# A change to a kernel

A Trainium2 kernel in raw Bass. Each change is traced through the code before it is run; then its result is given, and at the end why.

## The inputs

From the reference program:

~~~python
kernel_name = 'mk_prb_d1_jaxref_r8_9cd6d6'
~~~

The reference program's inputs, by name, type and shape:

~~~text
L0_attn_x: float32 [32, 256, 128]
L0_attn_W_x: float32 [256, 128]
L0_attn_b_x: float32 [256]
L0_attn_W_g: float32 [256, 128]
L0_attn_b_g: float32 [256]
L0_attn_conv_w: float32 [256, 1, 3]
L0_attn_conv_b: float32 [256]
L0_attn_A_raw: float32 [256, 16]
L0_attn_B_ssm: float32 [256, 16]
L0_attn_C_ssm: float32 [256, 16]
L0_attn_W_dt: float32 [256, 128]
L0_attn_b_dt: float32 [256]
L0_attn_W_out: float32 [128, 256]
L0_attn_b_out: float32 [128]
L0_attn_ln_g: float32 [128]
L0_attn_ln_b: float32 [128]
L0_ffn_W1: float32 [8, 128, 512]
L0_ffn_b1: float32 [8, 512]
L0_ffn_W2: float32 [8, 512, 128]
L0_ffn_b2: float32 [8, 128]
~~~

## The kernel

This version passes the check below. Parts that the changes do not touch are left out, as marked.

~~~python
from contextlib import ExitStack
import concourse.bass as bass
from concourse import mybir
ALU = mybir.AluOpType
ACT = mybir.ActivationFunctionType
AX_X = mybir.AxisListType.X
F32 = mybir.dt.float32
F32R = mybir.dt.float32r
BF16 = mybir.dt.bfloat16
I32 = mybir.dt.int32
U32 = mybir.dt.uint32
P = 128
Q = 32
NQ = P // Q
FT = 256
EPS = 1e-5
SOFT = 20.0
DT_MIN, DT_MAX = 0.001, 2.0
ROUND = 12582912.0
def ssm_moe_layer(nc, x, W_x, b_x, W_g, b_g, conv_w, conv_b, A_raw, B_ssm, C_ssm, W_dt, b_dt,
                  W_out, b_out, ln_g, ln_b, W1, b1, W2, b2, out):
    B, L, D = x.shape
    H, S = A_raw.shape
    E, _, DFF = W1.shape
    assert D == P and H % P == 0 and DFF % P == 0 and L % P == 0
    NTOK = B * L
    NT = NTOK // P
    HB = H // P
    KB = DFF // P
    NC = L // Q
    BC = B * NC
    CH = 512
    NCH = NTOK // CH
    TPC = CH // P
    NG = P // NQ
    NPAIR = HB * NG // 2
    PPB = NG // 2
    MAXT = (NTOK + E * (FT - 1)) // FT
    ROWS = (MAXT + 3) * FT
    PIECES = [0, NT // 8, NT // 2, NT]
    QT = len(PIECES) - 1
    NACT = [6, 12, 23]
    XT8 = NT // 8
    GB = 4
    NGATE = B // GB
    FH = FT // P
    CUT = [0, 4, 6, 8, 10, 12, 14, 16]
    NF = len(CUT) - 1
    NYP = 8
    NLOW = 3
    with ExitStack() as ctx:
        def sb(name, shape, dt=F32):
            return ctx.enter_context(nc.sbuf_tensor(name, shape, dt))
        def sem(name):
            return ctx.enter_context(nc.semaphore(name))
        xs_dram = nc.dram_tensor("sorted_tokens", [ROWS, D], F32).ap()
        ys_dram = nc.dram_tensor("sorted_outputs", [ROWS, D], F32).ap()
        xn_dram = nc.dram_tensor("normalised_tokens", [NTOK, D], F32).ap()
        RA = sb("RA", [P, NTOK])
        RB = sb("RB", [P, HB, NTOK])
        RC = sb("RC", [P, HB, NTOK])
        XN = RA[:, :].rearrange("p (t d) -> p t d", d=D)
        UT = [RA[:, :].rearrange("p (g c) -> p g c", g=NG), RC[:, 0, :].rearrange("p (g c) -> p g c", g=NG)]
        YT = [RC[:, 1, :], RA[:, :]]
        YW = [a.rearrange("p (r c w) -> p r c w", r=PPB, w=2) for a in (RA[:, :], RC[:, 0, :])]
        INTRA = RB[:, 0, 0:NTOK // 2].rearrange("p (g m) -> p g m", m=2 * Q)
        NGRP = HB * NG
        INJ = RB[:, 1, 0:NGRP * NQ * S].rearrange("p (g m) -> p g m", m=NQ * S)
        READ = RB[:, 1, NGRP * NQ * S:NGRP * NQ * S + NPAIR * P].rearrange("p (r m) -> p r m", m=P)
        RR = sb("RR", [P, 7 * CH], F32R)
        NSLOT = 4
        iot = sb("iot", [P, 2 + E])
        tile1, tile256, e64 = iot[:, 0:1], iot[:, 1:2], iot[:, 2:2 + E]
        need = sb("need", [P, 1], I32)
        needr = sb("needr", [1, MAXT + 3], I32)
        xh = [RR[:, s * CH:(s + 1) * CH] for s in range(2)]
        xl = [RR[:, (2 + s) * CH:(3 + s) * CH] for s in range(2)]
        PW = RR[:, 4 * CH:4 * CH + 2 * 3 * HB * P].rearrange("p (v j m) -> p v j m", v=2, m=P)
        W1h = [RR[:, o * DFF:(o + 1) * DFF] for o in (0, 1, 4)]
        W1l = [RR[:, o * DFF:(o + 1) * DFF] for o in (2, 3, 5)]
        XT = sb("XT", [P, 2 * FT], F32R)
        XTF = sb("XTF", [P, 2 * FT])
        NTT = MAXT + 3
        TEXP = 25
        assert TEXP < NTOK // FT
        AR = sb("AR", [P, 11 * CH])
        ZERO = AR[:, 0:2 * CH]
        mb = [AR[:, (2 + s) * CH:(3 + s) * CH] for s in range(2)]
        eb = [AR[:, (4 + s) * CH:(5 + s) * CH] for s in range(2)]
        junk = AR[:, 6 * CH:7 * CH]
        W2S = [AR[:, s * DFF:(s + 1) * DFF].rearrange("p (k d) -> p k d", k=KB) for s in range(3)]
        RAWX = sb("RAWX", [P, DFF])
        W1RAW = [AR[:, 3 * CH:4 * CH], AR[:, 9 * CH:10 * CH], AR[:, 10 * CH:11 * CH], RAWX[:, :]]
        def raw_slot(k):
            return k + 1 if k < 2 else 0 if k % 2 == 0 else 3
        def raw_loads(k):
            return sum(raw_slot(j) == raw_slot(k) for j in range(k + 1))
        HID = [AR[:, (4 + 2 * n) * CH:(6 + 2 * n) * CH].rearrange("p (k t) -> p k t", k=KB) for n in range(2)]
        XSIN = sb("XSIN", [P, 2 * FT])
        YSB = AR[:, 8 * CH:9 * CH]
        TG = AR[:, 9 * CH:11 * CH]
        identity = sb("identity", [P, P])
        vrows = sb("vrows", [8 + E * KB, P])
        VC = sb("VC", [P, 8 + E * KB])
# ... lines 105 to 110 left out
        b2s = sb("b2s", [P, 3, D])
        b2p = sb("b2p", [P, D])
# ... lines 113 to 129 left out
        sumt = sb("sumt", [P, 1])
# ... lines 131 to 145 left out
        VG = (1, 3, 11, 12, 13, 15)
        VX = (0, 1, 2, 3)
        def scaled(g):
            by_v = sum(v <= g for v in VG)
            return g + 1 - by_v, by_v
        NREST = 20
# ... lines 152 to 155 left out
        def carve(region, n, dt=F32):
            a = region[:, o[0]:o[0] + n]
            o[0] += n
            return a if dt == F32 else a.bitcast(dt)
        RC1 = RC[:, 1, :]
        WRAW = carve(RC1, (3 * HB + HB) * D).rearrange("p (j d) -> p j d", d=D)
        WT = carve(RC1, 3 * HB * P)
        WOP = carve(RC1, HB * P).rearrange("p (b h) -> p b h", b=HB)
        ST = carve(RC1, NT * 6).rearrange("p (t k) -> p t k", k=6)
# ... lines 165 to 167 left out
        OH = carve(RC1, E * NT // 2, BF16)
        PI = carve(RC1, E * NT)
        PA = carve(RC1, E * NT)
        ONE = carve(RC1, E * NT)
        NUL = carve(RC1, P // 2, BF16)
        ONEB = carve(RC1, P // 2, BF16)
# ... lines 174 to 179 left out
        EX = carve(RC1, NS2).rearrange("p (b s j) -> p b s j", b=HB, s=S)
        ER = carve(RC1, HB * S * Q).rearrange("p (b s j) -> p b s j", b=HB, s=S)
        KP = carve(RC1, HB * (2 * Q - 1)).rearrange("p (b j) -> p b j", b=HB)
        TA = carve(RC1, HB * (Q + 1) * Q)
        TB = carve(RC1, HB * (Q + 1) * Q)
        D0 = [AR[:, 0:2 * BC], RAWX[:, :]]
        SX = [AR[:, 2 * (n + 1) * BC:2 * (n + 2) * BC] for n in range(2)]
        NDUO = NPAIR // 2
        DPB = PPB // 2
        TB8 = 8
        NB8 = NT // TB8
        TC = TB8 * D
        def batch(region, k):
            return region[:, k * TC:(k + 1) * TC].rearrange("p (t d) -> p t d", d=D)
        NAR = NB8 // 2
        GA = [batch(AR[:, 3 * CH:], n) for n in range(NAR)] + [batch(RB[:, 0, NTOK // 2:], n) for n in range(NB8 - NAR)]
        TH = NTOK // 4
        VV = [batch(RB[:, 1, o4:], k) for o4 in (0, 2 * TH, TH, 3 * TH) for k in range(2)]
        assert NB8 == 8 and NG * P == NTOK // 2 and NG * NQ * S == NTOK // 4 and PPB * P == NTOK // 4
        PS = ctx.enter_context(nc.psum_tensor("PS", [P, 8, 512], F32))
        ps = [PS[:, n, :] for n in range(8)]
        XB = [batch(RC[:, 1, :], NB8 - NAR + n) for n in range(NAR)] + [batch(RB[:, 0, :], n) for n in range(NB8 - NAR)]
        def strip(k, w, ab):
            n = 2 * w + ab if k == 0 else 3 - (2 * w + ab)
            return slice(Q * n, Q * (n + 1))
        def vpsum(t):
            return ps[(t // 4) % 8][:, (t % 4) * D:(t % 4 + 1) * D]
        def vv(t):
            return VV[t // TB8][:, t % TB8, :]
# ... lines 209 to 223 left out
        s_step2 = sem("sync_steps")
# ... lines 225 to 233 left out
        s_wh = sem("weights_high_ready")
        s_wl = sem("weights_low_ready")
# ... lines 236 to 241 left out
        s_wr = sem("weights_copied")
# ... lines 243 to 256 left out
        s_pr = [[sem(f"projected_{n}_{hb}") for hb in range(HB)] for n in ("dt", "u", "g")]
        s_min = [sem(f"clamped_ready_{hb}") for hb in range(HB)]
        s_sumx = sem("x_summed")
        s_sumv = sem("dt_input_summed")
# ... lines 261 to 265 left out
        s_sig = sem("gate_piece_ready")
# ... lines 267 to 275 left out
        s_b2 = sem("b2_pair_ready")
# ... lines 277 to 284 left out
        s_yad = sem("expert_bias_added")
        s_yst = sem("expert_output_stored")
# ... lines 287 to 306 left out
        ys_v = ys_dram.rearrange("(t h p) d -> t p h d", h=FH, p=P)
        xs_z = xs_dram.rearrange("(p r) d -> p (r d)", p=P)
        ZR = 2 * CH // D
        XSR = ROWS // P
        NZ = -(-XSR // ZR)
        YR = (ROWS - NTOK) // P
        NY = -(-YR // ZR)
# ... lines 314 to 323 left out
        NSMALL = len(small)
        def slot(i):
            return bass.ds((i & 1) * FT, FT)
        def tile_of(region, i):
            return region[:, slot(i)].rearrange("p (h d) -> p h d", h=FH)
        def gate_cols(n):
            return slice(n * GB * L, (n + 1) * GB * L)
        def expert_bounds(eng):
            eng.wait_ge(s_bnd, 1)
            return [0, *nc.values_load_multi_w_load_instructions(tsi[0:1, :], engines=(eng.engine,), min_val=1, max_val=MAXT)[1]]
        block = ctx.enter_context(nc.Block())
        @block.sync
        def _(sp):
            sp.sem_inc(s_yst, 32)
            for q in range(8):
                sp.dma_start(XN[:, q * XT8:(q + 1) * XT8, :], x_v[:, q * XT8:(q + 1) * XT8, :]).then_inc(s_x[q], 16)
            for dst, src in small:
                sp.dma_start(dst, src, allow_slow_non_contiguous=True).then_inc(s_small, 16)
            sp.wait_ge(s_zero, 1)
            for n in range(NZ):
# ... lines 344 to 349 left out
            for k in range(2):
                sp.dma_start(W1RAW[raw_slot(k)], W1[k]).then_inc(s_w1[raw_slot(k)], 16)
            sp.wait_ge(s_nrm, QT)
            sp.wait_ge(s_nra, QT)
            def store_xn(c):
                if c >= 2:
                    sp.wait_ge(s_xt[c % 2], c // 2)
                sp.dma_start(xn_v[:, c * TPC:(c + 1) * TPC, :], XN[:, c * TPC:(c + 1) * TPC, :]).then_inc(s_xnd, 16)
            def load_w1(k):
                sp.dma_start(W1RAW[raw_slot(k)], W1[k % E]).then_inc(s_w1[raw_slot(k)], 16)
            def load_w2(k):
                sp.dma_start(W2S[k % 3], W2[k % E].rearrange("(k p) d -> p k d", p=P)).then_inc(s_w2[k % 3], 16)
                sp.dma_start(b2s[:, k % 3, :], b2[k % E:k % E + 1, :].broadcast_to([P, D])).then_inc(s_w2[k % 3], 16)
# ... lines 363 to 365 left out
            sp.wait_ge(s_need, 1)
            sp.dma_start(needr[:, :], need[0:MAXT + 3, 0:1], allow_slow_non_contiguous=True).then_inc(s_needr, 16)
            for c in range(6, 12):
                store_xn(c)
            sp.wait_ge(s_needr, 16)
            def wait_rows(i):
                sp.wait_ge(s_ready, sp.value_load(needr[0:1, i], min_val=1, max_val=NT))
            def load_tile(t):
                for q in range(NQ):
                    part = xs_v[q][t] if isinstance(t, int) else xs_v[q][bass.ds(t, 1)].rearrange("o b k a -> b (o k) a")
                    sp.dma_start(XSIN[Q * q:Q * q + Q, slot(t)].rearrange("p (k a) -> p k a", a=Q), part).then_inc(s_xs, 16)
            wait_rows(slice(0, 1))
            load_tile(0)
            sp.wait_ge(s_fill, 16 * NZ)
            sp.wait_ge(s_fily, 16 * NY)
            for s in range(2):
                load_w2(s)
            wait_rows(slice(1, 2))
            sp.wait_ge(s_xs, 16 * NQ)
            load_tile(1)
            for c in range(12, NCH):
                store_xn(c)
            sp.wait_ge(s_tt, 1)
            wait_rows(slice(2, 3))
            sp.wait_ge(s_xs, 2 * 16 * NQ)
            load_tile(2)
# ... lines 392 to 397 left out
            for g in range(E):
# ... lines 399 to 403 left out
                    load_w1(g + 3)
                if 1 <= g < E - 1:
                    sp.wait_ge(s_m2, bounds[g])
                    load_w2(g + 2)
                with sp.Fori(bounds[g], bounds[g + 1]) as i:
                    sp.wait_ge(s_xs, i * (16 * NQ) + 3 * 16 * NQ)
                    sp.sem_inc(s_step2, 1)
                    sp.wait_ge(s_tt, i + 2)
                    sp.sem_inc(s_step2, 1)
                    wait_rows(bass.ds(i + 3, 1))
                    sp.sem_inc(s_step2, 1)
                    load_tile(i + 3)
                    sp.wait_ge(s_yad, i + 1)
                    sp.sem_inc(s_step2, 1)
                    sp.wait_ge(s_yst, i * 16 + 32)
                    sp.sem_inc(s_step2, 1)
                    sp.dma_start(ys_v[bass.ds(i, 1)].rearrange("o p h d -> p (o h) d"), tile_of(YSB, i)).then_inc(s_yst, 16)
            def load_x(n):
                sp.dma_start(XB[n], x_v[:, n * TB8:(n + 1) * TB8, :]).then_inc(s_xg[n], 16)
            def load_xn(n):
                sp.dma_start(VV[n], xn_v[:, n * TB8:(n + 1) * TB8, :]).then_inc(s_xr[n], 16)
            sp.wait_ge(s_xs, bounds[E] * (16 * NQ) + 3 * 16 * NQ)
            sp.sem_inc(s_step2, 1)
            sp.wait_ge(s_tt, bounds[E] + 3)
            sp.sem_inc(s_xs, 16 * NQ * (NTT - NTOK // FT - 3))
            sp.wait_ge(s_m2, bounds[E])
            sp.sem_inc(s_step2, 1)
            sp.wait_ge(s_yst, bounds[E] * 16 + 32)
            sp.sem_inc(s_step2, 1)
            sp.wait_ge(s_mat, 1)
            for n in range(NAR):
# ... lines 435 to 454 left out
        def _(pool):
# ... lines 456 to 478 left out
            for q in range(QT):
# ... lines 480 to 483 left out
                ins.then_inc(s_nrm, 1)
                if q == 0:
                    pool.wait_ge(s_wr, 2)
                    pool.wait_ge(s_wh, 2)
                    nc.gpsimd.tensor_tensor(PW[:, 1, :, :].rearrange("p j m -> p (j m)"), WT,
                                            PW[:, 0, :, :].rearrange("p j m -> p (j m)").bitcast(F32), ALU.subtract).then_inc(s_wl, 1)
            bounds = expert_bounds(pool)
            pool.wait_ge(s_nrm, QT)
            pool.wait_ge(s_nra, QT)
            pool.wait_ge(s_pos, 1)
            pool.wait_ge(s_fill, 16 * NZ)
            for t in range(NT + NSLOT):
# ... lines 496 to 498 left out
                if t < NT:
                    group = 15 * t // 8 + 3
                    if group < 6 * (NCH - 1):
                        c, part = divmod(group, 6)
                        pool.wait_ge(s_pr[part // 2][part % 2], c + 1)
                    else:
                        for n in range(2):
# ... lines 506 to 509 left out
            def low_part(i):
                pool.wait_ge(s_xtr, i + 1)
                nc.gpsimd.tensor_tensor(XT[:, FT:2 * FT], XTF[:, slot(i)], XT[:, 0:FT].bitcast(F32), ALU.subtract
                                        ).then_inc(s_xlo, 1)
            for g in range(E):
# ... lines 515 to 519 left out
                pool.wait_ge(s_w2[g % 3], 32 * (g // 3 + 1))
                pool.wait_ge(s_w2[(g + 1) % 3], 32 * ((g + 1) // 3 + 1))
                if g >= 1:
                    pool.wait_ge(s_yad, bounds[g])
                nc.gpsimd.tensor_tensor(b2p[:, :], b2s[:, g % 3, :], b2s[:, (g + 1) % 3, :], ALU.add).then_inc(s_b2, 1)
                pool.wait_ge(s_b2, 3 * g + 1)
                nc.gpsimd.tensor_scalar(b2p[:, :], b2p[:, :], 0.5, 0.0, ALU.mult, ALU.add).then_inc(s_b2, 1)
                pool.wait_ge(s_b2, 3 * g + 2)
                pool.wait_ge(s_small, 16 * NSMALL)
                nc.gpsimd.tensor_tensor(b2p[:, :], b2p[:, :], lnb[:, :], ALU.add).then_inc(s_b2, 1)
                pool.wait_ge(s_b2, 3 * g + 3)
                with pool.Fori(bounds[g], bounds[g + 1]) as i:
                    pool.wait_ge(s_ysb, i + 2)
                    nc.gpsimd.tensor_tensor(tile_of(YSB, i), tile_of(YSB, i), b2p[:, :].rearrange("p (o d) -> p o d", o=1).broadcast_to([P, FH, D]),
                                            ALU.add).then_inc(s_yad, 1)
                    with pool.If(i >= NLOW - 2):
                        with pool.If(i < bounds[E] - 1):
                            low_part(i + 2)
            pool.wait_ge(s_m2, bounds[E])
            pool.sem_inc(s_step, 1)
            pool.wait_ge(s_tt, bounds[E] + 3)
            pool.sem_inc(s_xlo, NTT - NTOK // FT)
            pool.wait_ge(s_yst, bounds[E] * 16 + 32)
            pool.sem_inc(s_step, 1)
            pool.wait_ge(s_mat, 1)
            early = 9 * NPAIR // 8
# ... lines 546 to 557 left out
        def _(act):
# ... lines 559 to 564 left out
            def quarter(q):
                act.wait_ge(s_lnv, q + 1)
                c = slice(PIECES[q], PIECES[q + 1])
                nc.scalar.activation(lt[5][:, c], lt[1][:, c], ACT.Ln, bias=epst).then_inc(s_act, 1)
                act.wait_ge(s_act, q + 1)
                nc.scalar.activation(rstd[:, c], lt[5][:, c], ACT.Exp, scale=-0.5).then_inc(s_lny, 1)
            def high(s, i):
                act.wait_ge(s_xt[s], i + 1)
                if not isinstance(i, int) or i:
                    act.wait_ge(s_pr[2][HB - 1], i * 2 + (s - 1))
                nc.scalar.activation(xh[s], ps[s], ACT.Copy, accum_out=sumx[:, bass.ds(i * 2 + s, 1)]).then_inc(s_hi[s], 1)
            def normalise(q):
                act.wait_ge(s_nmr, q + 1)
                for t in range(PIECES[q + 1] - NACT[q], PIECES[q + 1]):
                    ins = nc.scalar.activation(XN[:, t, :], XN[:, t, :], ACT.Identity, scale=rstd[:, t:t + 1],
                                               bias=nmr[:, t:t + 1])
                ins.then_inc(s_nra, 1)
            def weights():
                act.wait_ge(s_wt, 4 * HB)
                PWH = PW[:, 0, :, :].rearrange("p j m -> p (j m)")
                for b, n in ((0, 4 * P), (1, 2 * P)):
                    w = slice(b * 4 * P, b * 4 * P + n)
                    nc.scalar.activation(WT[:, w], ps[b][:, 0:n], ACT.Copy).then_inc(s_wr, 1)
                    nc.scalar.activation(PWH[:, w], ps[b][:, 0:n], ACT.Copy).then_inc(s_wh, 1)
                nc.scalar.activation(WoT[:, :, :].rearrange("p b d -> p (b d)"), ps[3][:, 2 * P:4 * P], ACT.Copy).then_inc(s_wo, 1)
            for q in range(QT):
                quarter(q)
                if q == QT - 1:
                    act.wait_ge(s_vt, 1)
                    nc.scalar.activation(VC[:, :], ps[2][:, 0:8 + E * KB], ACT.Copy).then_inc(s_vc, 1)
                    high(0, 0)
                    high(1, 0)
# ... lines 597 to 599 left out
            def gate_input(c):
                for hb in range(HB):
                    act.wait_ge(s_pr[2][hb], c + 1)
                    nc.scalar.activation(RC[:, hb, bass.ds(c * CH, CH)], ps[6 + hb], ACT.Identity,
                                         bias=bg[:, hb:hb + 1]).then_inc(s_ge[hb], 1)
            def softplus(c):
                for hb in range(HB):
                    act.wait_ge(s_min[hb], c + 1)
                    nc.scalar.activation(eb[hb], mb[hb], ACT.Exp).then_inc(s_exp[hb], 1)
                    act.wait_ge(s_exp[hb], c + 1)
                    nc.scalar.activation(eb[hb], eb[hb], ACT.Ln, bias=1.0, accum_out=acc1[:, hb, bass.ds(c, 1)]
                                         ).then_inc(s_ln[hb], 1)
# ... lines 612 to 634 left out
            act.wait_ge(s_w1[raw_slot(0)], 16)
            nc.scalar.activation(W1h[0], W1RAW[raw_slot(0)], ACT.Copy).then_inc(s_wsh, 1)
            act.wait_ge(s_tt, 1)
            nc.scalar.activation(XT[:, 0:FT], XTF[:, 0:FT], ACT.Copy).then_inc(s_xtr, 1)
            softplus(NCH - 1)
            gate_input(NCH - 1)
            nc.scalar.preload_act_table_set("exp_and_others")
            NPIECE = HB * NGATE
            RCF = RC[:, :, :].rearrange("p b t -> p (b t)")
            def gate_piece(n):
                z = RCF[:, bass.ds(n * (GB * L), GB * L)]
                nc.scalar.activation(z, z, ACT.Tanh, scale=0.5).then_inc(s_sig, 1)
            def place_tile(i):
                act.wait_ge(s_tt, i + 1)
                act.wait_ge(s_xlo, i)
                nc.scalar.activation(XT[:, 0:FT], XTF[:, slot(i)], ACT.Copy).then_inc(s_xtr, 1)
            for hb in range(HB):
                act.wait_ge(s_ge[hb], NCH)
                act.wait_ge(s_ln[hb], NCH)
            for g in range(E):
# ... lines 655 to 663 left out
                with act.Fori(bounds[g], bounds[g + 1]) as i:
# ... lines 665 to 679 left out
                    act.wait_ge(s_m2, i + 1)
                    act.wait_ge(s_yst, i * 16 + 16)
                    for h in range(FH):
                        ins = nc.scalar.activation(YSB[:, bass.ds((i & 1) * FT + h * D, D)], ps[5 + h][:, 0:D], ACT.Copy, scale=0.5)
                    ins.then_inc(s_ysb, 1)
            def decay(q):
                if q >= 2:
                    act.wait_ge(s_scan, q - 1)
                for k in range(2):
                    r = 2 * q + k
                    nc.scalar.activation(D0[q % 2][:, k * BC:(k + 1) * BC], cmask[:, :], ACT.Identity,
                                         scale=A32[:, r:r + 1]).then_inc(s_d0, 1)
            nc.scalar.preload_act_table_set("natural_log_exp_and_others")
            act.wait_ge(s_mat, 1)
# ... lines 694 to 702 left out
            def scale_groups(k):
                act.wait_ge(s_fr, k + 1)
                for g in range(CUT[k], CUT[k + 1]):
                    if g in VG:
                        continue
                    for t in range(4 * g, 4 * g + 4):
                        j = t - 4 * CUT[k]
                        ins = nc.scalar.activation(vv(t), vv(t) if g in VX else vpsum(t), ACT.Copy, scale=fs[k % 3][3][:, j:j + 1])
                    ins.then_inc(s_fn, 1)
# ... lines 712 to 732 left out
        def _(dve):
            count = [0]
            def link(ins):
                count[0] += 1
                ins.then_inc(s_dve, 1)
                dve.wait_ge(s_dve, count[0])
            V = nc.vector
# ... lines 740 to 750 left out
            def refine(v, y, a, b_):
                link(V.tensor_tensor(a, y, y, ALU.mult))
                link(V.tensor_tensor(b_, a, v, ALU.mult))
                link(V.tensor_scalar(a, b_, -0.5, 1.5, ALU.mult, ALU.add))
                link(V.tensor_tensor(y, y, a, ALU.mult))
            def variance(st, m, v, t1, t2):
                V.tensor_tensor(m, st[:, :, 1], st[:, :, 4], ALU.add)
                V.tensor_tensor(t1, st[:, :, 1], st[:, :, 4], ALU.subtract)
                link(V.tensor_tensor(v, st[:, :, 2], st[:, :, 5], ALU.add))
                link(V.scalar_tensor_tensor(t2, t1, 0.25, t1, ALU.mult, ALU.mult))
                V.tensor_scalar(m, m, 0.5, None, ALU.mult)
                link(V.scalar_tensor_tensor(t1, v, 1.0 / D, t2, ALU.mult, ALU.add))
# ... lines 763 to 779 left out
            def decay_inputs():
                one2, oneS = (ONE[:, 0:n].rearrange("p (b k) -> p b k", b=HB) for n in (HB, HB * S))
                dve.wait_ge(s_small, 16 * NSMALL)
                V.scalar_tensor_tensor(sv[:, :, :], Araw[:, :, :], SOFT, oneS, ALU.min, ALU.mult).then_inc(s_asp, 1)
                link(V.scalar_tensor_tensor(sv2[:, :, :], Araw[:, :, :], SOFT, oneS, ALU.subtract, ALU.mult))
                V.scalar_tensor_tensor(sv2[:, :, :], sv2[:, :, :], 0.0, oneS, ALU.max, ALU.mult)
                V.tensor_scalar(cwn[:, :, 1:2], cw[:, :, 1:2], -0.5, 0.5, ALU.mult, ALU.add)
                for k in (0, 2):
                    V.scalar_tensor_tensor(cwn[:, :, k:k + 1], cw[:, :, k:k + 1], -0.5, one2, ALU.mult, ALU.mult)
# ... lines 789 to 821 left out
            def low(s, i):
                dve.wait_ge(s_hi[s], i + 1)
                V.tensor_tensor(xl[s], ps[s], xh[s].bitcast(F32), ALU.subtract).then_inc(s_lo[s], 1)
# ... lines 825 to 845 left out
            def clamp(c, hb):
                dve.wait_ge(s_pr[0][hb], c + 1)
                if not isinstance(c, int) or c:
                    dve.wait_ge(s_exp[hb], c)
                V.scalar_tensor_tensor(mb[hb], ps[2 + hb], bdt[:, hb:hb + 1], softc.broadcast_to([P, CH]), ALU.add, ALU.min,
                                       accum_out=acc2[:, hb, bass.ds(c, 1)]).then_inc(s_min[hb], 1)
            def split_low(k):
                dve.wait_ge(s_wsh, k + 1)
                V.tensor_tensor(W1l[k % 3], W1RAW[raw_slot(k)], W1h[k % 3].bitcast(F32), ALU.subtract).then_inc(s_ws, 1)
            def split_weights(k):
                dve.wait_ge(s_w1[raw_slot(k)], 16 * raw_loads(k))
                V.tensor_copy(W1h[k % 3], W1RAW[raw_slot(k)]).then_inc(s_wsh, 1)
                split_low(k)
            def low_tile(i):
                dve.wait_ge(s_xtr, i + 1)
                V.tensor_tensor(XT[:, FT:2 * FT], XTF[:, slot(i)], XT[:, 0:FT].bitcast(F32), ALU.subtract
                                ).then_inc(s_xlo, 1)
            done = [0]
            def tiles_to(n):
                for i in range(done[0], min(n, NTT)):
                    dve.wait_ge(s_xs, 16 * NQ * (i + 1))
                    if i >= 2:
                        dve.wait_ge(s_xlo, i - 1)
                        dve.wait_ge(s_tt, i - 1)
                    V.transpose(XTF[:, slot(i)].rearrange("p (k b) -> p k b", b=Q),
                                XSIN[:, slot(i)].rearrange("p (k a) -> p k a", a=Q)).then_inc(s_tt, 1)
                    done[0] = i + 1
# ... lines 873 to 915 left out
            step(1, NCH // 2 - 1, last=True)
            dve.wait_ge(s_pr[2][HB - 1], NCH)
            split_weights(1)
            tiles_to(3)
            for hb in range(HB):
                dve.wait_ge(s_ue[hb], NCH)
            dve.wait_ge(s_ws, 2)
            def ahead(j):
                return (14 * j + 102) // 29
            for hb in range(HB):
                for n in range(NGATE):
                    c = gate_cols(n)
                    u, z = RB[:, hb, c], RC[:, hb, c]
                    u3 = u.rearrange("p (b l) -> p b l", l=L)
                    t3 = TG.rearrange("p (b l) -> p b l", l=L)
                    link(V.tensor_scalar(TG, u, cwn[:, hb, 1:2], cbn[:, hb:hb + 1], ALU.mult, ALU.add))
                    link(V.scalar_tensor_tensor(t3[:, :, 1:L], u3[:, :, 0:L - 1], cwn[:, hb, 0:1], t3[:, :, 1:L],
                                                ALU.mult, ALU.add))
                    link(V.scalar_tensor_tensor(t3[:, :, 0:L - 1], u3[:, :, 1:L], cwn[:, hb, 2:3], t3[:, :, 0:L - 1],
                                                ALU.mult, ALU.add))
                    third = 3 * (hb * NGATE + n)
                    if hb == 0 and n == 0:
                        low_tile(1)
                        tiles_to(4)
                        split_weights(2)
                    tiles_to(ahead(third + 1))
                    dve.wait_ge(s_sig, hb * NGATE + n + 1)
                    link(V.scalar_tensor_tensor(TG, z, 1.0, TG, ALU.subtract, ALU.mult))
                    if hb == 0 and n == 0:
                        low_tile(2)
                    link(V.tensor_tensor(z, u, TG, ALU.add))
                    tiles_to(ahead(third + 2))
                    if hb == 0 and n == 0:
                        dve.wait_ge(s_ready, NT)
                        dve.wait_ge(s_xnd, 16 * NCH)
                        dve.wait_ge(s_xt[0], NCH // 2)
                        dve.wait_ge(s_xt[1], NCH // 2)
                    w = GB * NC
                    link(V.transpose(UT[hb][:, :, n * w:(n + 1) * w].rearrange("p g c -> p c g"),
                                     z.rearrange("p (c i) -> p c i", i=Q)))
                    tiles_to(ahead(third + 3))
            for hb in range(HB):
                dve.wait_ge(s_min[hb], NCH)
                dve.wait_ge(s_ln[hb], NCH)
# ... lines 960 to 1012 left out
            KT = TA[:, 0:HB * Q * S].rearrange("p (b j s) -> p b j s", b=HB, s=S)
# ... lines 1014 to 1020 left out
            TO = TA[:, 0:HB * Q * Q].rearrange("p (b i j) -> p b i j", b=HB, j=Q)
            TT = TB[:, 0:HB * Q * Q].rearrange("p (b g i) -> p b g i", b=HB, i=Q)
# ... lines 1023 to 1036 left out
            IE = TA[:, 0:HB * S * Q].rearrange("p (b s j) -> p b s j", b=HB, s=S)
            IT = TB[:, 0:HB * S * Q].rearrange("p (b g s) -> p b g s", b=HB, s=S)
# ... lines 1039 to 1051 left out
            RD = TA.rearrange("p (b i x) -> p b i x", b=HB, x=Q)
# ... lines 1053 to 1084 left out
            def y_piece(hb, n):
                if n == 0:
                    dve.wait_ge(s_yev, (hb + 1) * PPB)
                if hb == 0 and n >= NB8 - NAR:
                    dve.wait_ge(s_xb, n - (NB8 - NAR) + 1)
                w = BC // NYP
                V.transpose(YT[hb][:, n * w * Q:(n + 1) * w * Q].rearrange("p (c i) -> p c i", i=Q),
                            YW[hb][:, :, n * w:(n + 1) * w, :].rearrange("p r c w -> p c r w")).then_inc(s_ytr, 1)
            def add_x(n):
                dve.wait_ge(s_gat[n], 16 * TB8)
                dve.wait_ge(s_xg[n], 16)
                V.tensor_tensor(GA[n], GA[n], XB[n], ALU.add).then_inc(s_xb, 1)
            XQ = (DPB - 3, DPB, DPB + 4, DPB + 7)
# ... lines 1098 to 1113 left out
            def scale_batch(k):
                w = 4 * (CUT[k + 1] - CUT[k])
                sq, a, _, y, b_ = (f[:, 0:w] for f in fs[k % 3])
                dve.wait_ge(s_fy, k + 1)
                link(V.tensor_tensor(a, y, y, ALU.mult))
                link(V.scalar_tensor_tensor(b_, sq, EPS * D, a, ALU.add, ALU.mult))
                link(V.scalar_tensor_tensor(a, b_, -0.5 / D, c15.broadcast_to([P, w]), ALU.mult, ALU.add))
                V.tensor_tensor(y, y, a, ALU.mult).then_inc(s_fr, 1)
            def add_residual(g):
                z = VV[g // 2][:, 4 * (g % 2):4 * (g % 2) + 4, :].rearrange("p t d -> p (t d)")
                dve.wait_ge(s_po, g + 1)
                dve.wait_ge(s_xr[g // 2], 16)
                V.tensor_tensor(z, z, ps[g % 8], ALU.add).then_inc(s_zx, 1)
            def scale_gain(g):
                k = max(j for j in range(NF) if CUT[j] <= g)
                dve.wait_ge(s_fr, k + 1)
                for t in range(4 * g, 4 * g + 4):
                    j = t - 4 * CUT[k]
                    ins = V.scalar_tensor_tensor(vv(t), vv(t) if g in VX else vpsum(t), fs[k % 3][3][:, j:j + 1], lng[:, :], ALU.mult, ALU.mult)
                ins.then_inc(s_fp, 1)
            def by_scalar(n):
                return [g for g in (2 * n, 2 * n + 1) if g not in VG]
            def gain(n):
                w = 4 * len(by_scalar(n))
                dve.wait_ge(s_fn, scaled(by_scalar(n)[-1])[0])
                part = VV[n][:, 0:w, :]
                V.tensor_tensor(part, part, lng[:, :].rearrange("p (o d) -> p o d", o=1).broadcast_to([P, w, D]), ALU.mult
                                ).then_inc(s_fg, 1)
            def add_base(n):
                dve.wait_ge(s_fg, sum(len(by_scalar(m)) > 0 for m in range(n + 1)))
                dve.wait_ge(s_fp, scaled(2 * n + 1)[1])
                dve.wait_ge(s_xb, n + 1)
                V.tensor_tensor(VV[n], VV[n], GA[n], ALU.add).then_inc(s_fo, 1)
# ... lines 1147 to 1197 left out
        def _(pe):
            T = nc.tensor
# ... lines 1200 to 1208 left out
            R = 8 + E * KB
            T.transpose(ps[2][:, 0:R], vrows[:, :], identity[0:R, 0:R]).then_inc(s_vt, 1)
            def transpose_chunk(s, i):
                t0 = (i * 2 + s) * TPC
                q = sum(t0 >= b for b in PIECES[1:])
                pe.wait_ge(s_nrm, q + 1)
                pe.wait_ge(s_nra, q + 1)
                if i:
                    pe.wait_ge(s_lo[s], i)
                for t in range(TPC):
                    ins = T.transpose(ps[s][:, t * P:(t + 1) * P], XN[:, t0 + t, :], identity[:, :])
                ins.then_inc(s_xt[s], 1)
            pe.wait_ge(s_wh, 2)
            transpose_chunk(0, 0)
            transpose_chunk(1, 0)
            pe.wait_ge(s_oh, 1)
            T.matmul(ps[6], NUL, OH, start=True, stop=True).then_inc(s_rank, 1)
            T.matmul(ps[7], ONEB, OH, start=True, stop=True).then_inc(s_rank, 1)
            def project(s, i, parts=range(3)):
                c = i * 2 + s
                pe.wait_ge(s_lo[s], i + 1)
                for j in parts:
                    free = (s_min, s_ue, s_ge)[j]
                    for hb in range(HB):
                        if not isinstance(c, int) or c:
                            pe.wait_ge(free[hb], c)
                        n, bank = j * HB + hb, ps[2 + 2 * j + hb]
                        T.matmul(bank, PW[:, 0, n, :], xh[s], start=True, stop=False)
                        T.matmul(bank, PW[:, 0, n, :], xl[s], start=False, stop=False)
                        T.matmul(bank, PW[:, 1, n, :], xh[s], start=False, stop=True).then_inc(s_pr[j][hb], 1)
            pe.wait_ge(s_wl, 1)
            pe.wait_ge(s_wo, 1)
            pe.wait_ge(s_vc, 1)
            project(0, 0, [0, 1])
# ... lines 1243 to 1256 left out
            pe.wait_ge(s_sumx, 1)
            for hb in range(HB):
                for v in range(2):
                    ins = T.matmul(ps[1][:, hb:hb + 1], PW[:, v, hb, :].bitcast(F32), sumt[:, :], start=(v == 0), stop=(v == 1))
            ins.then_inc(s_sumv, 1)
            project(1, i, [1, 2])
            for hb in range(HB):
# ... lines 1264 to 1311 left out
            def out_bank(r, w):
                return ps[2 + 2 * (r % 3) + w][:, 0:BC]
# ... lines 1314 to 1354 left out
            def second_half(n):
                pe.wait_ge(s_ytr, NYP + n * NYP // (NT // 4) + 1)
                for t in range(4 * n, 4 * n + 4):
                    ins = T.matmul(vpsum(t), YT[1][:, t * P:(t + 1) * P], WoT[:, 1, :], start=False, stop=(t % 4 == 3))
                ins.then_inc(s_po, 1)
# ... lines 1360 to 1366 left out
_INS = ['x', 'W_x', 'b_x', 'W_g', 'b_g', 'conv_w', 'conv_b', 'A_raw', 'B_ssm', 'C_ssm', 'W_dt', 'b_dt', 'W_out', 'b_out',
        'ln_g', 'ln_b']
_INS = ['L0_attn_' + n for n in _INS] + ['L0_ffn_' + n for n in ('W1', 'b1', 'W2', 'b2')]
_OUTS = [((32, 256, 128), 'float32')]
def kernel(**inputs):
# ... lines 1372 to 1377 left out
    for name in _INS:
        a = _np.ascontiguousarray(inputs[name])
        arrays[f"in_{name}_dram"] = a
        args.append(nc.dram_tensor(f"in_{name}_dram", a.shape, _mybir.dt.from_np(a.dtype), kind="ExternalInput").ap())
    for i, (shape, dtype) in enumerate(_OUTS):
        dt = _mybir.dt.from_np(_np.dtype(dtype))
        args.append(nc.dram_tensor(f"out_{i}_dram", shape, dt, kind="ExternalOutput").ap())
# ... lines 1385 to 1389 left out
~~~

## The check

Each version is built for the chip and then run in the instruction-level simulator with its race detector on. The run must end, and the outputs must be finite and agree with the reference within bounds. A version can fail by a data race, a semaphore race, a deadlock, NaN or inf, wrong values, a read of memory that it has not written, or a refusal by the build. The simulator fills memory that was never written with NaN and refuses most reads of bytes that still belong to an earlier tile.

## Change 1, to the kernel above

~~~diff
--- before.py
+++ after.py
@@ -47,7 +47,7 @@
     CUT = [0, 4, 6, 8, 10, 12, 14, 16]
     NF = len(CUT) - 1
     NYP = 8
-    NLOW = 3
+    NLOW = 6
     with ExitStack() as ctx:
         def sb(name, shape, dt=F32):
             return ctx.enter_context(nc.sbuf_tensor(name, shape, dt))
@@ -67,7 +67,8 @@
         NGRP = HB * NG
         INJ = RB[:, 1, 0:NGRP * NQ * S].rearrange("p (g m) -> p g m", m=NQ * S)
         READ = RB[:, 1, NGRP * NQ * S:NGRP * NQ * S + NPAIR * P].rearrange("p (r m) -> p r m", m=P)
-        RR = sb("RR", [P, 7 * CH], F32R)
+        RR = sb("RR", [P, 6 * CH], F32R)
+        XT = sb("XT", [P, 2 * FT], F32R)
         NSLOT = 4
         iot = sb("iot", [P, 2 + E])
         tile1, tile256, e64 = iot[:, 0:1], iot[:, 1:2], iot[:, 2:2 + E]
@@ -75,30 +76,35 @@
         needr = sb("needr", [1, MAXT + 3], I32)
         xh = [RR[:, s * CH:(s + 1) * CH] for s in range(2)]
         xl = [RR[:, (2 + s) * CH:(3 + s) * CH] for s in range(2)]
-        PW = RR[:, 4 * CH:4 * CH + 2 * 3 * HB * P].rearrange("p (v j m) -> p v j m", v=2, m=P)
+        PWD = XT[:, :].rearrange("p (v j m) -> p v j m", v=2, m=P)
+        PWR = RR[:, 4 * CH:4 * CH + 4 * HB * P].rearrange("p (v j m) -> p v j m", v=2, m=P)
+        assert PWD.shape[2] == HB
+        def pw(v, n):
+            return PWD[:, v, n, :] if n < HB else PWR[:, v, n - HB, :]
         W1h = [RR[:, o * DFF:(o + 1) * DFF] for o in (0, 1, 4)]
         W1l = [RR[:, o * DFF:(o + 1) * DFF] for o in (2, 3, 5)]
-        XT = sb("XT", [P, 2 * FT], F32R)
         XTF = sb("XTF", [P, 2 * FT])
         NTT = MAXT + 3
         TEXP = 25
         assert TEXP < NTOK // FT
-        AR = sb("AR", [P, 11 * CH])
+        AR = sb("AR", [P, 12 * CH])
         ZERO = AR[:, 0:2 * CH]
         mb = [AR[:, (2 + s) * CH:(3 + s) * CH] for s in range(2)]
         eb = [AR[:, (4 + s) * CH:(5 + s) * CH] for s in range(2)]
         junk = AR[:, 6 * CH:7 * CH]
         W2S = [AR[:, s * DFF:(s + 1) * DFF].rearrange("p (k d) -> p k d", k=KB) for s in range(3)]
         RAWX = sb("RAWX", [P, DFF])
-        W1RAW = [AR[:, 3 * CH:4 * CH], AR[:, 9 * CH:10 * CH], AR[:, 10 * CH:11 * CH], RAWX[:, :]]
+        W1RAW = [AR[:, 3 * CH:4 * CH], AR[:, 10 * CH:11 * CH], AR[:, 11 * CH:12 * CH], RAWX[:, :]]
         def raw_slot(k):
             return k + 1 if k < 2 else 0 if k % 2 == 0 else 3
         def raw_loads(k):
             return sum(raw_slot(j) == raw_slot(k) for j in range(k + 1))
         HID = [AR[:, (4 + 2 * n) * CH:(6 + 2 * n) * CH].rearrange("p (k t) -> p k t", k=KB) for n in range(2)]
         XSIN = sb("XSIN", [P, 2 * FT])
-        YSB = AR[:, 8 * CH:9 * CH]
-        TG = AR[:, 9 * CH:11 * CH]
+        NY4 = 4
+        LATE = 2
+        YSB = AR[:, 8 * CH:10 * CH]
+        TG = AR[:, 10 * CH:12 * CH]
         identity = sb("identity", [P, P])
         vrows = sb("vrows", [8 + E * KB, P])
         VC = sb("VC", [P, 8 + E * KB])
@@ -326,6 +332,8 @@
             return bass.ds((i & 1) * FT, FT)
         def tile_of(region, i):
             return region[:, slot(i)].rearrange("p (h d) -> p h d", h=FH)
+        def output_of(i):
+            return YSB[:, bass.ds((i & (NY4 - 1)) * FT, FT)].rearrange("p (h d) -> p h d", h=FH)
         def gate_cols(n):
             return slice(n * GB * L, (n + 1) * GB * L)
         def expert_bounds(eng):
@@ -334,7 +342,8 @@
         block = ctx.enter_context(nc.Block())
         @block.sync
         def _(sp):
-            sp.sem_inc(s_yst, 32)
+            sp.sem_inc(s_yst, 16 * NY4)
+            sp.sem_inc(s_yad, LATE)
             for q in range(8):
                 sp.dma_start(XN[:, q * XT8:(q + 1) * XT8, :], x_v[:, q * XT8:(q + 1) * XT8, :]).then_inc(s_x[q], 16)
             for dst, src in small:
@@ -374,6 +383,13 @@
                 for q in range(NQ):
                     part = xs_v[q][t] if isinstance(t, int) else xs_v[q][bass.ds(t, 1)].rearrange("o b k a -> b (o k) a")
                     sp.dma_start(XSIN[Q * q:Q * q + Q, slot(t)].rearrange("p (k a) -> p k a", a=Q), part).then_inc(s_xs, 16)
+            def store_tile(i):
+                sp.wait_ge(s_yad, i + 1)
+                sp.sem_inc(s_step2, 1)
+                sp.wait_ge(s_yst, i * 16 + 16 * (NY4 - LATE))
+                sp.sem_inc(s_step2, 1)
+                j = nc.s_assert_within(i - LATE, 0, MAXT, skip_runtime_bounds_check_because="the If, or over LATE tiles")
+                sp.dma_start(ys_v[bass.ds(j, 1)].rearrange("o p h d -> p (o h) d"), output_of(j)).then_inc(s_yst, 16)
             wait_rows(slice(0, 1))
             load_tile(0)
             sp.wait_ge(s_fill, 16 * NZ)
@@ -413,11 +429,10 @@
                     wait_rows(bass.ds(i + 3, 1))
                     sp.sem_inc(s_step2, 1)
                     load_tile(i + 3)
-                    sp.wait_ge(s_yad, i + 1)
-                    sp.sem_inc(s_step2, 1)
-                    sp.wait_ge(s_yst, i * 16 + 32)
-                    sp.sem_inc(s_step2, 1)
-                    sp.dma_start(ys_v[bass.ds(i, 1)].rearrange("o p h d -> p (o h) d"), tile_of(YSB, i)).then_inc(s_yst, 16)
+                    with sp.If(i >= LATE):
+                        store_tile(i)
+            for n in range(LATE):
+                store_tile(bounds[E] + n)
             def load_x(n):
                 sp.dma_start(XB[n], x_v[:, n * TB8:(n + 1) * TB8, :]).then_inc(s_xg[n], 16)
             def load_xn(n):
@@ -428,7 +443,7 @@
             sp.sem_inc(s_xs, 16 * NQ * (NTT - NTOK // FT - 3))
             sp.wait_ge(s_m2, bounds[E])
             sp.sem_inc(s_step2, 1)
-            sp.wait_ge(s_yst, bounds[E] * 16 + 32)
+            sp.wait_ge(s_yst, bounds[E] * 16 + 16 * NY4)
             sp.sem_inc(s_step2, 1)
             sp.wait_ge(s_mat, 1)
             for n in range(NAR):
@@ -484,9 +499,11 @@
                 ins.then_inc(s_nrm, 1)
                 if q == 0:
                     pool.wait_ge(s_wr, 2)
-                    pool.wait_ge(s_wh, 2)
-                    nc.gpsimd.tensor_tensor(PW[:, 1, :, :].rearrange("p j m -> p (j m)"), WT,
-                                            PW[:, 0, :, :].rearrange("p j m -> p (j m)").bitcast(F32), ALU.subtract).then_inc(s_wl, 1)
+                    pool.wait_ge(s_wh, 3)
+                    for part, w in ((PWD, WT[:, 0:2 * P]), (PWR, WT[:, 2 * P:6 * P])):
+                        nc.gpsimd.tensor_tensor(part[:, 1, :, :].rearrange("p j m -> p (j m)"), w,
+                                                part[:, 0, :, :].rearrange("p j m -> p (j m)").bitcast(F32), ALU.subtract
+                                                ).then_inc(s_wl, 1)
             bounds = expert_bounds(pool)
             pool.wait_ge(s_nrm, QT)
             pool.wait_ge(s_nra, QT)
@@ -520,7 +537,7 @@
                 pool.wait_ge(s_w2[g % 3], 32 * (g // 3 + 1))
                 pool.wait_ge(s_w2[(g + 1) % 3], 32 * ((g + 1) // 3 + 1))
                 if g >= 1:
-                    pool.wait_ge(s_yad, bounds[g])
+                    pool.wait_ge(s_yad, bounds[g] + LATE)
                 nc.gpsimd.tensor_tensor(b2p[:, :], b2s[:, g % 3, :], b2s[:, (g + 1) % 3, :], ALU.add).then_inc(s_b2, 1)
                 pool.wait_ge(s_b2, 3 * g + 1)
                 nc.gpsimd.tensor_scalar(b2p[:, :], b2p[:, :], 0.5, 0.0, ALU.mult, ALU.add).then_inc(s_b2, 1)
@@ -530,7 +547,7 @@
                 pool.wait_ge(s_b2, 3 * g + 3)
                 with pool.Fori(bounds[g], bounds[g + 1]) as i:
                     pool.wait_ge(s_ysb, i + 2)
-                    nc.gpsimd.tensor_tensor(tile_of(YSB, i), tile_of(YSB, i), b2p[:, :].rearrange("p (o d) -> p o d", o=1).broadcast_to([P, FH, D]),
+                    nc.gpsimd.tensor_tensor(output_of(i), output_of(i), b2p[:, :].rearrange("p (o d) -> p o d", o=1).broadcast_to([P, FH, D]),
                                             ALU.add).then_inc(s_yad, 1)
                     with pool.If(i >= NLOW - 2):
                         with pool.If(i < bounds[E] - 1):
@@ -539,7 +556,7 @@
             pool.sem_inc(s_step, 1)
             pool.wait_ge(s_tt, bounds[E] + 3)
             pool.sem_inc(s_xlo, NTT - NTOK // FT)
-            pool.wait_ge(s_yst, bounds[E] * 16 + 32)
+            pool.wait_ge(s_yst, bounds[E] * 16 + 16 * NY4)
             pool.sem_inc(s_step, 1)
             pool.wait_ge(s_mat, 1)
             early = 9 * NPAIR // 8
@@ -581,11 +598,11 @@
                 ins.then_inc(s_nra, 1)
             def weights():
                 act.wait_ge(s_wt, 4 * HB)
-                PWH = PW[:, 0, :, :].rearrange("p j m -> p (j m)")
                 for b, n in ((0, 4 * P), (1, 2 * P)):
-                    w = slice(b * 4 * P, b * 4 * P + n)
-                    nc.scalar.activation(WT[:, w], ps[b][:, 0:n], ACT.Copy).then_inc(s_wr, 1)
-                    nc.scalar.activation(PWH[:, w], ps[b][:, 0:n], ACT.Copy).then_inc(s_wh, 1)
+                    nc.scalar.activation(WT[:, b * 4 * P:b * 4 * P + n], ps[b][:, 0:n], ACT.Copy).then_inc(s_wr, 1)
+                for dst, src in ((PWD[:, 0, :, :], ps[0][:, 0:2 * P]), (PWR[:, 0, 0:2, :], ps[0][:, 2 * P:4 * P]),
+                                 (PWR[:, 0, 2:4, :], ps[1][:, 0:2 * P])):
+                    nc.scalar.activation(dst.rearrange("p j m -> p (j m)"), src, ACT.Copy).then_inc(s_wh, 1)
                 nc.scalar.activation(WoT[:, :, :].rearrange("p b d -> p (b d)"), ps[3][:, 2 * P:4 * P], ACT.Copy).then_inc(s_wo, 1)
             for q in range(QT):
                 quarter(q)
@@ -635,6 +652,7 @@
             act.wait_ge(s_w1[raw_slot(0)], 16)
             nc.scalar.activation(W1h[0], W1RAW[raw_slot(0)], ACT.Copy).then_inc(s_wsh, 1)
             act.wait_ge(s_tt, 1)
+            act.wait_ge(s_sumv, 1)
             nc.scalar.activation(XT[:, 0:FT], XTF[:, 0:FT], ACT.Copy).then_inc(s_xtr, 1)
             softplus(NCH - 1)
             gate_input(NCH - 1)
@@ -680,7 +698,7 @@
                     act.wait_ge(s_m2, i + 1)
                     act.wait_ge(s_yst, i * 16 + 16)
                     for h in range(FH):
-                        ins = nc.scalar.activation(YSB[:, bass.ds((i & 1) * FT + h * D, D)], ps[5 + h][:, 0:D], ACT.Copy, scale=0.5)
+                        ins = nc.scalar.activation(YSB[:, bass.ds((i & (NY4 - 1)) * FT + h * D, D)], ps[5 + h][:, 0:D], ACT.Copy, scale=0.5)
                     ins.then_inc(s_ysb, 1)
             def decay(q):
                 if q >= 2:
@@ -921,39 +939,57 @@
                 dve.wait_ge(s_ue[hb], NCH)
             dve.wait_ge(s_ws, 2)
             def ahead(j):
-                return (14 * j + 102) // 29
+                return (14 * j + 88) // 29
+            LOW_AT = {(0, 1): 1, (1, 0): 2, (1, 4): 3, (2, 4): 4, (3, 4): 5}
+            TILES_AT = {(0, 2): 4, (1, 2): 5, (2, 2): 6, (3, 1): 7}
+            NLATE = 4
+            assert sorted(LOW_AT.values()) == list(range(1, NLOW))
+            def between(piece, spot):
+                if (piece, spot) in LOW_AT:
+                    low_tile(LOW_AT[piece, spot])
+                if (piece, spot) in TILES_AT:
+                    tiles_to(TILES_AT[piece, spot])
+            def to_states(hb, n):
+                w = GB * NC
+                link(V.transpose(UT[hb][:, :, n * w:(n + 1) * w].rearrange("p g c -> p c g"),
+                                 RC[:, hb, gate_cols(n)].rearrange("p (c i) -> p c i", i=Q)))
             for hb in range(HB):
                 for n in range(NGATE):
                     c = gate_cols(n)
                     u, z = RB[:, hb, c], RC[:, hb, c]
                     u3 = u.rearrange("p (b l) -> p b l", l=L)
                     t3 = TG.rearrange("p (b l) -> p b l", l=L)
+                    piece = hb * NGATE + n
+                    third = 3 * piece
                     link(V.tensor_scalar(TG, u, cwn[:, hb, 1:2], cbn[:, hb:hb + 1], ALU.mult, ALU.add))
+                    between(piece, 0)
                     link(V.scalar_tensor_tensor(t3[:, :, 1:L], u3[:, :, 0:L - 1], cwn[:, hb, 0:1], t3[:, :, 1:L],
                                                 ALU.mult, ALU.add))
+                    between(piece, 1)
                     link(V.scalar_tensor_tensor(t3[:, :, 0:L - 1], u3[:, :, 1:L], cwn[:, hb, 2:3], t3[:, :, 0:L - 1],
                                                 ALU.mult, ALU.add))
-                    third = 3 * (hb * NGATE + n)
-                    if hb == 0 and n == 0:
-                        low_tile(1)
-                        tiles_to(4)
+                    between(piece, 2)
+                    if piece == 0:
                         split_weights(2)
-                    tiles_to(ahead(third + 1))
-                    dve.wait_ge(s_sig, hb * NGATE + n + 1)
+                    if piece >= NLATE:
+                        tiles_to(ahead(third + 1))
+                    dve.wait_ge(s_sig, piece + 1)
                     link(V.scalar_tensor_tensor(TG, z, 1.0, TG, ALU.subtract, ALU.mult))
-                    if hb == 0 and n == 0:
-                        low_tile(2)
                     link(V.tensor_tensor(z, u, TG, ALU.add))
-                    tiles_to(ahead(third + 2))
-                    if hb == 0 and n == 0:
+                    between(piece, 4)
+                    if piece == NLATE - 1:
                         dve.wait_ge(s_ready, NT)
                         dve.wait_ge(s_xnd, 16 * NCH)
                         dve.wait_ge(s_xt[0], NCH // 2)
                         dve.wait_ge(s_xt[1], NCH // 2)
-                    w = GB * NC
-                    link(V.transpose(UT[hb][:, :, n * w:(n + 1) * w].rearrange("p g c -> p c g"),
-                                     z.rearrange("p (c i) -> p c i", i=Q)))
-                    tiles_to(ahead(third + 3))
+                        for m in range(NLATE):
+                            to_states(0, m)
+                            if m == 1:
+                                tiles_to(8)
+                    if piece >= NLATE:
+                        tiles_to(ahead(third + 2))
+                        to_states(hb, n)
+                        tiles_to(ahead(third + 3))
             for hb in range(HB):
                 dve.wait_ge(s_min[hb], NCH)
                 dve.wait_ge(s_ln[hb], NCH)
@@ -1218,7 +1254,7 @@
                 for t in range(TPC):
                     ins = T.transpose(ps[s][:, t * P:(t + 1) * P], XN[:, t0 + t, :], identity[:, :])
                 ins.then_inc(s_xt[s], 1)
-            pe.wait_ge(s_wh, 2)
+            pe.wait_ge(s_wh, 3)
             transpose_chunk(0, 0)
             transpose_chunk(1, 0)
             pe.wait_ge(s_oh, 1)
@@ -1233,10 +1269,10 @@
                         if not isinstance(c, int) or c:
                             pe.wait_ge(free[hb], c)
                         n, bank = j * HB + hb, ps[2 + 2 * j + hb]
-                        T.matmul(bank, PW[:, 0, n, :], xh[s], start=True, stop=False)
-                        T.matmul(bank, PW[:, 0, n, :], xl[s], start=False, stop=False)
-                        T.matmul(bank, PW[:, 1, n, :], xh[s], start=False, stop=True).then_inc(s_pr[j][hb], 1)
-            pe.wait_ge(s_wl, 1)
+                        T.matmul(bank, pw(0, n), xh[s], start=True, stop=False)
+                        T.matmul(bank, pw(0, n), xl[s], start=False, stop=False)
+                        T.matmul(bank, pw(1, n), xh[s], start=False, stop=True).then_inc(s_pr[j][hb], 1)
+            pe.wait_ge(s_wl, 2)
             pe.wait_ge(s_wo, 1)
             pe.wait_ge(s_vc, 1)
             project(0, 0, [0, 1])
@@ -1257,7 +1293,7 @@
             pe.wait_ge(s_sumx, 1)
             for hb in range(HB):
                 for v in range(2):
-                    ins = T.matmul(ps[1][:, hb:hb + 1], PW[:, v, hb, :].bitcast(F32), sumt[:, :], start=(v == 0), stop=(v == 1))
+                    ins = T.matmul(ps[1][:, hb:hb + 1], pw(v, hb).bitcast(F32), sumt[:, :], start=(v == 0), stop=(v == 1))
             ins.then_inc(s_sumv, 1)
             project(1, i, [1, 2])
             for hb in range(HB):
~~~

### Trace

1. Hunks in order.
 - NLOW goes 3→6.
 - RR goes 7·CH→6·CH. XT moves up, and PW splits into PWD (over XT) and PWR (RR from 4·CH).
 - AR goes 11·CH→12·CH. W1RAW slots 1 and 2 and TG shift by CH, and YSB doubles to four slots.
 - `output_of` is new.
 - SP presets are now s_yst 64 and s_yad 2. `store_tile` runs LATE=2 behind, with two stores after the loops, and the end waits use 16*NY4.
 - Pool: two subtractions (s_wl), s_wh 3, s_yad +LATE.
 - ACT: three high copies, a new s_sumv wait, YSB slot `i & 3`.
 - DVE: tables for low_tile and tiles_to, and piece transposes deferred to piece 3.
 - PE: `pw(v, n)`, s_wh 3, s_wl 2.

2. Sizes. B=32, L=256, D=128, so NTOK=8192 and NT=64. NGATE=8, which gives 16 pieces.
 - PWD is 2·2·128=512 columns, exactly XT. PWR is 4·2·128=1024 columns at 2048..3072, exactly the end of RR. W1l[2] is RR 2560..3072, inside.
 - YSB is 4096..5120, four slots of 256. TG is 5120..6144, the end of AR.
 - RR loses 512 columns and AR gains 512, so SBUF use is unchanged.
 - GA still covers AR 1536..5632. Raw slots 1 and 2 serve only k=0,1, and `dve.wait_ge(s_ws, 2)` stands before TG is written.

3. Are the weight copies in the right places? n=0,1 come from `ps[0][:, 0:2 * P]`, n=2,3 from ps[0] 256:512, n=4,5 from ps[1] 0:256. `pw` maps n<2 to PWD and the rest to PWR n-2, so the mapping agrees. The low parts use WT 0:256 and 256:768 after s_wr 2 and s_wh 3, three increments in all. PE waits for s_wh 3 before transpose_chunk overwrites banks 0 and 1, and for s_wl 2 before project. Each operand is SBUF for Pool, and ACT reads PSUM and writes SBUF, which is legal.

4. Can XT be overwritten by tile 0 while PWD is still needed? PWD is read by part 0 of project and by the sumv matmuls. After those comes `project(1, i, [1, 2])`, where n is 2..5, PWR only. Earlier parts are partly in left-out lines 1243-1256, but the printed list [1, 2] leaves part 0 before it. The Trainium skill's TensorE page says matmuls complete in program order, so the increment on the last sumv matmul covers them. ACT has `act.wait_ge(s_sumv, 1)` before its XT write, and DVE's low for tile 0 follows s_xtr.

5. Does that new wait close a cycle? ACT now holds softplus(15) and gate_input(15) until sumv. PE for chunk 15 part 0 needs s_min 15, that is clamp(14), which needs s_exp 14. clamp(15) itself needs s_exp 15, from softplus(14). Neither needs softplus(15). Parts 1 and 2 of chunk 15 come after sumv. The producer of s_sumx is in `step`, left out; its input is the accumulations of `high`. No cycle appears in printed lines.

6. Output ring, s_yst. The preset is 64. ACT for tile i waits for 16i+16 = 64+16(i-3), so stores 0..i-4 are finished, the last user of slot i&3. For i=0..3 the preset suffices. At i=4 the value 80 means store 0 has landed. The store of j=i-2 waits for 16i+32 = 16j+64, so all earlier stores are complete and two DMAs never share the count in flight. For b=bounds[E], the tail stores j=b-2 and b-1 with waits 16b+32 and 16b+48. The final wait 16b+64 counts all b stores.

7. s_yad. The preset is 2, and the store of j waits for i+1=j+3, met only by Pool's bias of tile j. SP issued the preset itself, earlier in its queue. Pool's `bounds[g] + LATE` needs the preset and its own bounds[g] increments, and no other increment can replace either. Tail: n=1 waits for b+2, the exact total. `output_of(j)` with j=i-2 gives (i-2)&3, the slot ACT wrote for tile j. Index j is at most MAXT-1 and the DRAM view has MAXT+3 tiles.

8. What else did the removed per-tile s_yad wait order? `load_w2(g + 2)` overwrites b2s slot (g-1)%3 after s_m2 reaches bounds[g]. Through s_yad SP has now seen tiles only up to bounds[g]-3 biased, where formerly it was bounds[g]-1. Pool reads b2s for expert g-1 before that expert's first bias. If expert g-1 has three or more tiles, tile bounds[g]-3 belongs to it and the read is ordered. With one or two tiles it would not be. The [P, 512] bank taking OH (E·NT columns) gives E=8, so the average is 4 tiles per expert before rounding. Even routing gives at least 4; only skewed routing would expose a race. This remains a risk, not a shown failure.

9. DVE lows against tile slots. Transposing tile t needs s_xlo≥t-1.
 - Tile 3 at (0,2): lows 0,1, and low 1 is at (0,1).
 - Tile 4 at (1,2): low 2 at (1,0).
 - Tile 5 at (2,2): low 3 at (1,4).
 - Tile 6 at (3,1): low 4 at (2,4).
 - Tile 7 after m=1: low 5 at (3,4).

 Each low's tile has been transposed earlier: low 4 uses tile 4 from (1,2), low 5 uses tile 5 from (2,2). Pool starts at i>=4 with low 6. Its s_xtr≥7 comes through place_tile(6), which waits for s_xlo 6, so the two incrementing engines are ordered.

10. Can loads starve DVE? SP iteration i loads i+3. Tile 6 comes in iteration 3, after store 0, which needs only tile 0 biased. Tile 7 comes in iteration 4, after store 1. If bounds[1]=4, SP stops for m2 of tile 3, whose low is done at (1,4), before DVE asks for tile 7. ACT's tile k needs store k-4, issued in SP iteration k-2 with s_tt≥k, already true when tile k computes. No cycle there.

11. Can s_sig starve the lows? DVE reaches the waits for sig 1,2,3,4 with lows up to 1,2,3,4 done. ACT's placement of gate_piece is in left-out lines 655-679. One piece per tile fits. A slower placement would hang, and this cannot be settled from print.

12. Deferred transposes. Pieces 0..3 remain in RC[:,0] until piece 3, where `for m in range(NLATE)` transposes all four after the ready, xnd and xt waits that protect RA. Pieces 4..7 follow singly. UT[1], which overwrites RC[:,0], begins at piece 8, after all hb 0 transposes, each closed by `link`. The last ahead value is (672+88)//29=26, as before. At piece 4, ahead(13)=9 requires low 6, from Pool iteration 4, which waits on nothing DVE issues later.

13. Weighing. The riskiest new access is XT holding the dt weights, closed by `act.wait_ge(s_sumv, 1)`. The four-slot YSB counts come out exact. What remains open is b2s under skewed routing (step 8) and the unseen gate_piece rate (step 11). Neither is shown to fail, so a pass is expected.

Verdict before the run: it passes the check (chance of passing: 80 in 100).

### Result

The version failed with a data race.

~~~text
RaceCondition: Single-core race (core 0)
WRITE(b2s) without proper synchronization with prior op READ(b2s) which is Pool instruction #193, but this WRITE is only synchronized with Pool instructions through #192. The current op is SDMA packets on HWDGE queue of SP (qSPDynamicHW) engines 0,1,2,3,4,5,6,7,8,9,10,11,12,13,14,15 (#204 on engine 0).
Prior Instruction I-1931 :  PL TensorTensor wait:S[expert_bias_added]>=R[Pool_tmp_1928] out=[dt.float32@b2p_set:[[128, 128], [1, 128]]] in=[dt.float32@b2s_set+256:[[384, 128], [1, 128]], dt.float32@b2s_set:[[384, 128], [1, 128]]] op=AluOpType.add  update:S[b2_pair_ready]++1
Current Instruction I-606 :  SP DMACopy out=[dt.float32@b2s_set+256:[[384, 128], [1, 128]]] in=[dt.float32@in_L0_ffn_b2_dram_set+640:[[0, 128], [1, 128]]] queue=qSPDynamicHW mode=Copy oob_is_err=True cce_op=AluOpType.bypass single_packet=False ant_dge_precooked=True  update:S[w2_loaded_2]+=16
~~~

## Trying a fix

Step 8 found it. Source offset 640 is row 5, so the current write is `load_w2(5)` at g=3, into slot 2. The prior Pool read takes slots 2 and 0, expert 2. The store lag exposes it; `s_b2` at 3*g - 2 counts that read directly.

~~~diff
--- before.py
+++ after.py
@@ -420,4 +420,5 @@
                     load_w1(g + 3)
                 if 1 <= g < E - 1:
+                    sp.wait_ge(s_b2, 3 * g - 2)
                     sp.wait_ge(s_m2, bounds[g])
                     load_w2(g + 2)
~~~

The count 3*g - 2 is reached by the first add of expert g-1, the last reader of the slot, whatever its tile count; for g=3 it is 7. Later increments of `s_b2` are Pool's own and each follows a wait on the earlier one. That add needs weights and tiles which SP has already issued, so no cycle appears. The unseen placing of `gate_piece`, or another race behind this one, remains the main risk; a pass is likely. Chance of passing: 83 in 100.

The patched version passed the check.

The run confirms that the reported race is gone and that no second fault shows on these inputs; the patched version was not run on a chip. The wait cures the fault. With three or more tiles in expert g-1 it adds no order; with fewer, SP and all that it queues next are held until Pool's first add for that expert. That no cycle arises rests partly on left-out lines.

## Why change 1 failed

The deciding rule, that a DMA overwrite must wait for a compute engine's earlier read of the same bytes, is the message's. Before the change, `sp.wait_ge(s_yad, i + 1)` for the last tile of expert g-1 proved all its biases done, and the b2s add precedes them. `sp.wait_ge(s_m2, bounds[g])` does not cover that read when expert g-1 has fewer than three tiles. After the change SP's `s_yad` waits prove biases only up to tile bounds[g] - 3, so when expert g-1 has fewer than three tiles SP's DMA and that Pool read are left unordered, and a chip could load expert 5's bias over bytes still to be read and give wrong values (not run).

The trace in hindsight. Step 8 reached the exact place and the exact arithmetic, then set the fault aside because "only skewed routing would expose a race", and step 13 found it "Neither is shown to fail". Near-balanced routing was assumed. The printed code has per-expert loops over runtime values, `pool.Fori(bounds[g], bounds[g + 1])`, and no printed line demands three tiles of an expert. An average of four promises nothing for each expert, so a missing order that one short expert exposes should have led the forecast.

Step 11's worry about the gate pieces was not what the run reported. The patched version differs from the failing one only by the `s_b2` wait, so it keeps that gate schedule, and it passed.

To carry over. When a semaphore is preset or a store is made to lag by some tiles, list every other buffer that its old wait protected, and test each with the shortest run of tiles that the runtime loop bounds allow, not with the average.
